# A change to a kernel

A Trainium2 kernel in Tile. Each change is traced through the code before it is run; then its result is given, and at the end why.

## The reference

~~~python
import numpy as np
import jax
import jax.numpy as jnp
def _softmax(x, axis=-1):
    return jax.nn.softmax(x, axis=axis)
def _gelu(x):
    return jax.nn.gelu(x, approximate=True)
def _silu(x):
    return jax.nn.silu(x)
def _sigmoid(x):
    return jax.nn.sigmoid(x)
def _layernorm(x, axis=-1, eps=1e-05):
    m = jnp.mean(x, axis=axis, keepdims=True)
    v = jnp.var(x, axis=axis, keepdims=True)
    return (x - m) / jnp.sqrt(v + eps)
def _scatter_add(tgt, idx, src, axis=0):
    return tgt.at[idx].add(src)
def _segment_sum(src, seg, n):
    return jax.ops.segment_sum(src, seg, n)
kernel_name = 'mk_xattn_seq_d1_seqx_r4_088bf2'
def setup_inputs(seed: int=0):
    np.random.seed(seed)
    _w = jnp.asarray
    def _rec_inputs():
        import jax
        import jax.numpy as jnp
        _rk = jax.random.key(seed)
        x = -0.000719 + 1.001 * jax.random.normal(jax.random.fold_in(_rk, 1), (8, 112, 320), jnp.float32)
        _lenS = 112 - jax.random.randint(jax.random.fold_in(_rk, 7), (8,), 0, max(1, 112 // 4) + 1, jnp.int32)
        _lenS2 = 375 - jax.random.randint(jax.random.fold_in(_rk, 8), (8,), 0, max(1, 375 // 4) + 1, jnp.int32)
        _ctx_2048P = jax.random.normal(jax.random.fold_in(_rk, 11), (8, 16, 512), jnp.float32)
        _ctx_2048c = jax.random.dirichlet(jax.random.fold_in(_rk, 511), 0.3 * jnp.ones((16,), jnp.float32), (8, 375))
        _ctx_2048t = jnp.einsum('bsk,bkd->bsd', _ctx_2048c, _ctx_2048P)
        _ctx_2048t = _ctx_2048t * jax.lax.rsqrt(jnp.mean(jnp.square(_ctx_2048t)) + 1e-12) * 0.953939
        ctx_2048 = 0.00257118 + 0.99863 * (_ctx_2048t + 0.3 * jax.random.normal(jax.random.fold_in(_rk, 611), (8, 375, 512), jnp.float32))
        fside_S_0 = jax.random.uniform(jax.random.fold_in(_rk, 12), (112,), jnp.float32, 0.0, 0.999706)
        return (x, ctx_2048, fside_S_0)
    x, ctx_2048, fside_S_0 = _rec_inputs()
    def _L0_xattn_setup():
        import jax, jax.numpy as jnp
        import numpy as np
        HEADS = 20
        NUM_TOKENS = 4
        IP_SCALE = 1.0
        SEM_SCALE = 0.5
        RESCALE = 1.0
        EPS = 1e-12
        def _l2norm(x, axis=-1):
            n = jnp.sqrt(jnp.sum(x * x, axis=axis, keepdims=True))
            return x / jnp.maximum(n, EPS)
        key = jax.random.key(seed)
        ks = jax.random.split(key, 10)
        B, S, C = (2, 256, 320)
        T, E = (81, 512)
        inp = {'hidden_states': jax.random.normal(ks[0], (B, S, C), jnp.float32), 'encoder_hidden_states': jax.random.normal(ks[1], (B, T, E), jnp.float32), 'spatial_mask': jax.random.uniform(ks[2], (S,), jnp.float32), 'W_q': jax.random.normal(ks[3], (C, C), jnp.float32) * C ** (-0.5), 'W_k': jax.random.normal(ks[4], (E, C), jnp.float32) * E ** (-0.5), 'W_v': jax.random.normal(ks[5], (E, C), jnp.float32) * E ** (-0.5), 'W_k_ip': jax.random.normal(ks[6], (E, C), jnp.float32) * E ** (-0.5), 'W_v_ip': jax.random.normal(ks[7], (E, C), jnp.float32) * E ** (-0.5), 'W_out': jax.random.normal(ks[8], (C, C), jnp.float32) * C ** (-0.5), 'b_out': jnp.zeros((C,), jnp.float32)}
        return inp
    _L0_xattn_all = _L0_xattn_setup()
    _L0_xattn_in = {k: v for k, v in _L0_xattn_all.items() if k in ('W_q', 'W_k', 'W_v', 'W_k_ip', 'W_v_ip', 'W_out', 'b_out')}
    del _L0_xattn_all
    return {'x': x, 'ctx_2048': ctx_2048, 'fside_S_0': fside_S_0, 'L0_xattn_W_q': _L0_xattn_in['W_q'], 'L0_xattn_W_k': _L0_xattn_in['W_k'], 'L0_xattn_W_v': _L0_xattn_in['W_v'], 'L0_xattn_W_k_ip': _L0_xattn_in['W_k_ip'], 'L0_xattn_W_v_ip': _L0_xattn_in['W_v_ip'], 'L0_xattn_W_out': _L0_xattn_in['W_out'], 'L0_xattn_b_out': _L0_xattn_in['b_out']}
def reference(x, ctx_2048, fside_S_0, L0_xattn_W_q, L0_xattn_W_k, L0_xattn_W_v, L0_xattn_W_k_ip, L0_xattn_W_v_ip, L0_xattn_W_out, L0_xattn_b_out):
    import jax
    import jax.numpy as jnp
    def _L0_xattn_ref(hidden_states, encoder_hidden_states, spatial_mask, W_q, W_k, W_v, W_k_ip, W_v_ip, W_out, b_out):
        import jax, jax.numpy as jnp
        import numpy as np
        HEADS = 20
        NUM_TOKENS = 4
        IP_SCALE = 1.0
        SEM_SCALE = 0.5
        RESCALE = 1.0
        EPS = 1e-12
        def _l2norm(x, axis=-1):
            n = jnp.sqrt(jnp.sum(x * x, axis=axis, keepdims=True))
            return x / jnp.maximum(n, EPS)
        B, S, C = hidden_states.shape
        H = HEADS
        Dh = C // H
        attn_scale = Dh ** (-0.5)
        residual = hidden_states
        text_ehs = encoder_hidden_states[:, :-NUM_TOKENS]
        ip_ehs = encoder_hidden_states[:, -NUM_TOKENS:]
        def heads(x):
            return x.reshape(B, -1, H, Dh).transpose(0, 2, 1, 3)
        q = heads(hidden_states @ W_q)
        k_t = heads(text_ehs @ W_k)
        v_t = heads(text_ehs @ W_v)
        scores_t = jnp.einsum('bhsd,bhtd->bhst', q, k_t) * attn_scale
        probs_t = jax.nn.softmax(scores_t, axis=-1)
        text_out = jnp.einsum('bhst,bhtd->bhsd', probs_t, v_t)
        text_out = text_out.transpose(0, 2, 1, 3).reshape(B, S, C)
        k_ip = heads(ip_ehs @ W_k_ip)
        v_ip = heads(ip_ehs @ W_v_ip)
        attn_scores = jnp.einsum('bhsd,bhnd->bhsn', q, k_ip) * attn_scale
        qsem = jnp.einsum('bhst,bte->bhse', probs_t, text_ehs)
        qsem = _l2norm(qsem)
        ip_n = _l2norm(ip_ehs)
        sem = jnp.einsum('bhse,bne->bhsn', qsem, ip_n)
        sem = jax.lax.stop_gradient(sem)
        fused = attn_scores + SEM_SCALE * sem
        probs_ip = jax.nn.softmax(fused, axis=-1)
        probs_ip = probs_ip * spatial_mask[None, None, :, None]
        ip_out = jnp.einsum('bhsn,bhnd->bhsd', probs_ip, v_ip)
        ip_out = ip_out.transpose(0, 2, 1, 3).reshape(B, S, C)
        out = text_out + IP_SCALE * ip_out
        out = out @ W_out + b_out
        out = out + residual
        return out / RESCALE
    x = _L0_xattn_ref(x, ctx_2048, fside_S_0, L0_xattn_W_q, L0_xattn_W_k, L0_xattn_W_v, L0_xattn_W_k_ip, L0_xattn_W_v_ip, L0_xattn_W_out, L0_xattn_b_out)
    return x
_drawn_inputs = setup_inputs
def setup_inputs(seed=0):
    import zlib
    import numpy as np
    out = dict(_drawn_inputs(seed))
    spreads = {'L0_xattn_b_out': (0.0, 0.1)}
    factors = {}
    for name, (base, spread) in spreads.items():
        noise = np.random.default_rng([zlib.crc32(name.encode()), seed]).standard_normal(out[name].shape)
        drawn = base * np.exp(spread * noise) if base else spread * noise
        out[name] = jnp.asarray(drawn.astype(out[name].dtype))
    for name, factor in factors.items():
        out[name] = (out[name] * factor).astype(out[name].dtype)
    return out
~~~

## The kernel

This version passes the check below. Parts that the changes do not touch are left out, as marked.

~~~python
from contextlib import ExitStack
import concourse.bass as bass
import concourse.tile as tile
from concourse import mybir
from concourse.masks import make_identity
from concourse._compat import with_exitstack
F32 = mybir.dt.float32
AF = mybir.ActivationFunctionType
ALU = mybir.AluOpType
AX = mybir.AxisListType
HEADS = 20
NIP = 4
SEM_SCALE = 0.5
EPS = 1e-12
@with_exitstack
def kernel_body(
    ctx: ExitStack,
    tc: tile.TileContext,
    x: bass.AP,
    ehs: bass.AP,
    smask: bass.AP,
    w_q: bass.AP,
# ... lines 23 to 29 left out
):
    nc = tc.nc
    P = 128
    B, S, C = x.shape
    T, E = ehs.shape[1:]
    H = HEADS
    D = C // H
    TT = T - NIP
    NT = (T + P - 1) // P
    TP = NT * P
    NE = E // P
    HC = P // D
    NC = (C + P - 1) // P
    CP = NC * P
    FULL = C // P
    REST = C - FULL * P
    RG = 32
    HN = H * NIP
    VW = NIP + 1 + D
    UW = TT + VW
    UV = UW - D
    SCALE = D ** -0.5
    N = B * NIP
    GROUP = 4
    NG = H // GROUP
    BLK = TP // RG
    QN = P // RG
    WC = [UW - c * P for c in range(NT)]
    GCOL = [sum(WC[:c]) for c in range(NT + 1)]
    GW = GCOL[NT]
    UCOL = QN * GW
    assert (H, D, NC, NT, P) == (20, 16, 3, 3, 128) and RG == 2 * D
    groups = [[i * HC + 2 * a + r for a in range(GROUP)] for i in range(2) for r in range(2)]
    groups.append([2 * HC + a for a in range(GROUP)])
    const = ctx.enter_context(tc.tile_pool(name="const", bufs=1))
    io = ctx.enter_context(tc.tile_pool(name="io", bufs=2))
    work = ctx.enter_context(tc.tile_pool(name="work", bufs=2))
    small = ctx.enter_context(tc.tile_pool(name="small", bufs=3))
    dram = ctx.enter_context(tc.tile_pool(name="dram", bufs=2, space=bass.MemoryType.DRAM))
    ps_qd = ctx.enter_context(tc.tile_pool(name="ps_qd", bufs=4, space=bass.MemoryType.PSUM))
    ps_sc = ctx.enter_context(tc.tile_pool(name="ps_sc", bufs=2, space=bass.MemoryType.PSUM))
    ps_mm = ctx.enter_context(tc.tile_pool(name="ps_mm", bufs=2, space=bass.MemoryType.PSUM))
    def bank(name, spare=False):
        if spare:
            return ps_sc.tile([P, 512], F32, tag="sc", name=name)
        return ps_mm.tile([P, 512], F32, tag="mm", name=name)
# ... lines 76 to 79 left out
    x_sb = const.tile([S, B, C], F32, tag="x_sb", name="x_sb")
    wq_sb = const.tile([P, NC, CP], F32, tag="wq_sb", name="wq_sb")
    wk_sb = const.tile([P, NE, CP], F32, tag="wk_sb", name="wk_sb")
    wv_sb = const.tile([P, NE, C + REST], F32, tag="wv_sb", name="wv_sb")
    wip = work.tile([P, UCOL], F32, tag="u", name="wip")
    wkip_sb = wip[:, : NE * CP].rearrange("p (e f) -> p e f", f=CP)
    wvip_sb = wip[:, NE * CP : NE * (CP + C)].rearrange("p (e f) -> p e f", f=C)
    wo_sb = const.tile([P, NC, C], F32, tag="wo_sb", name="wo_sb")
    ip_sb = const.tile([N, E], F32, tag="ip_sb", name="ip_sb")
    sm_sb = const.tile([S, 1], F32, tag="sm_sb", name="sm_sb")
    bias_sb = const.tile([S, C], F32, tag="bias_sb", name="bias_sb")
    def load_channels(eng, t, w):
        eng.dma_start(t[:, :FULL, :C], w[: FULL * P, :].rearrange("(i p) f -> p i f", p=P))
        eng.dma_start(t[:REST, FULL, :C], w[FULL * P :, :])
    def load_embed(eng, t, w):
        eng.dma_start(t[:, :, :C], w.rearrange("(e p) f -> p e f", p=P))
    def spread(eng, t):
        v = t[:, :, FULL * P :].rearrange("p k (a r d) -> p k a r d", r=2, d=D)
        for a in (3, 2, 1):
            eng.tensor_copy(v[:, :, a, 0, :], v[:, :, a // 2, a % 2, :])
        eng.memset(v[:, :, :, 1, :], 0.0)
    def load_ctx(b):
        ct = io.tile([P, NT, E], F32, tag="ct", name=f"ct_{b}")
        for c in range(NT):
            rows = min(P, T - c * P)
            some = rows - rows % 16
            nc.sync.dma_start(ct[:some, c, :], ehs[b, c * P : c * P + some, :])
            if some < rows:
                nc.sync.dma_start(ct[some:rows, c, :], ehs[b, c * P + some : c * P + rows, :])
        return ct
    loaded = {0: load_ctx(0)}
    nc.scalar.dma_start(ip_sb, ehs[:, TT:, :])
    wv_in = work.tile([P, BLK, P], F32, tag="xgT", name="wv_in")
# ... lines 113 to 118 left out
    ident = const.tile([P, P], F32, tag="ident", name="ident")
    make_identity(nc, ident)
    nc.gpsimd.memset(wq_sb[REST:, FULL, :], 0.0)
    half = const.tile([P, P], F32, tag="half", name="half")
# ... lines 123 to 125 left out
    hmask = const.tile([P, HC], F32, tag="hmask", name="hmask")
# ... lines 127 to 130 left out
    emask = const.tile([P, 2], F32, tag="emask", name="emask")
# ... lines 132 to 134 left out
    ug = const.tile([P, GCOL[NT]], F32, tag="ug", name="ug")
# ... lines 136 to 138 left out
    NX = 2
    x_ring = []
    for i in range(NX):
        xt = const.tile([P, QN, TP], F32, tag=f"xg_{i}", name=f"xg_{i}")
        nc.gpsimd.memset(xt, 0.0)
        x_ring.append(xt)
    attn_ring = []
    for i in range(2):
        attn_ring.append(const.tile([S, CP], F32, tag=f"attn_{i}", name=f"attn_{i}"))
    k3 = const.tile([P, NT, GROUP, 2, D], F32, tag="k3", name="k3")
    def more_constants():
        nc.gpsimd.memset(k3[:, :, :, 1, :], 0.0)
        nc.gpsimd.memset(wo_sb[REST:, FULL, :], 0.0)
        for at in attn_ring:
            nc.gpsimd.memset(at[:, C:], 0.0)
    ipT = const.tile([P, NE, N], F32, tag="ipT", name="ipT")
    ipnT = const.tile([P, NE, N], F32, tag="ipnT", name="ipnT")
    kipb = const.tile([P, NC, B, HC, NIP], F32, tag="kipb", name="kipb")
    vipd = dram.tile([N, C], F32, tag="vipd", name="vipd", bufs=1)
    def order_values():
        wv_by = wv_sb[:, :, :C].rearrange("p e (a g d) -> p e a g d", g=NG, d=D)
        for i in range(FULL):
            nc.vector.tensor_copy(
                wv_by[:, :, :, 2 * i : 2 * i + 2, :],
                wv_in[:, :, i * P : (i + 1) * P].rearrange("p e (a r d) -> p e a r d", r=2, d=D),
            )
        nc.vector.tensor_copy(
            wv_by[:, :, :, 2 * FULL, :],
            wv_in[:, :, FULL * P :].rearrange("p e (a d) -> p e a d", d=D),
        )
    def normalised_prompts():
        sq = work.tile([N, E], F32, tag="ipn", name="ipsq", bufs=1)
        ss = small.tile([N, 1], F32, tag="ipss", name="ipss", bufs=1)
        nc.vector.tensor_tensor_reduce(
            out=sq, in0=ip_sb, in1=ip_sb, scale=1.0, scalar=0.0, op0=ALU.mult, op1=ALU.add,
            accum_out=ss,
        )
        nc.vector.tensor_scalar_max(ss, ss, EPS * EPS)
        rn = small.tile([N, 1], F32, tag="iprn", name="iprn", bufs=1)
        nc.scalar.activation(rn, ss, AF.Sqrt)
        nc.vector.reciprocal(rn, rn)
        ipn = work.tile([N, E], F32, tag="ipn", name="ipn", bufs=1)
        nc.vector.tensor_scalar(ipn, ip_sb, rn, 0.5, op0=ALU.mult, op1=ALU.mult)
        yield
        for src, dst, n in ((ipn, ipnT, "n"), (ip_sb, ipT, "r")):
            ps = bank(f"ps_ipT{n}")
            for e in range(NE):
                nc.tensor.transpose(
                    ps[:, e * N : (e + 1) * N], src[:, e * P : (e + 1) * P], ident[:N, :N]
                )
            nc.vector.tensor_copy(
                dst, ps[:, : NE * N].rearrange("p (e n) -> p e n", n=N)
            )
        yield
    def prompt_projections():
        spread(nc.gpsimd, wkip_sb)
        for i in range(NC):
# ... lines 196 to 204 left out
            kip = work.tile([P, N], F32, tag="kip", name=f"kip_{i}")
# ... lines 206 to 213 left out
        ps = bank("ps_vip")
# ... lines 215 to 218 left out
        vip = work.tile([N, C], F32, tag="vip", name="vip", bufs=1)
# ... lines 220 to 225 left out
    def project_queries(bs):
        n = len(bs)
        xT = work.tile([P, NC, 2 * S], F32, tag="xT", name=f"xT_{bs[0]}", bufs=1)
        qT = work.tile([P, NC, 2 * S], F32, tag="qT", name=f"qT_{bs[0]}", bufs=2)
        qm = work.tile([P, NC, 2, 2 * S], F32, tag="qm", name=f"qm_{bs[0]}", bufs=2)
        for j, b in enumerate(bs):
            queries[b] = (qT, qm, j)
        nc.gpsimd.memset(xT[REST:, FULL, :], 0.0)
        for i in range(NC):
            cn = min(P, C - i * P)
            if bs[0] == 0:
                ps = ps_qd.tile([P, 512], F32, tag="qd", name=f"ps_x_0_{i}")
            else:
                ps = bank(f"ps_x_{bs[0]}_{i}", spare=bs[0] > 1 and i > 0)
            for j, b in enumerate(bs):
                nc.tensor.transpose(
                    ps[:cn, j * S : (j + 1) * S], x_sb[:, b, i * P : i * P + cn], ident[:S, :S]
                )
            nc.scalar.copy(xT[:cn, i, : n * S], ps[:cn, : n * S])
            yield
        for i in range(NC):
            ps = bank(f"ps_q_{bs[0]}_{i}")
            for j in range(NC):
                nc.tensor.matmul(
                    ps[:, : n * S],
                    wq_sb[:, j, i * P : (i + 1) * P],
                    xT[:, j, : n * S],
                    start=(j == 0),
                    stop=(j == NC - 1),
                )
            for r in range(2 if i < FULL else 1):
                nc.vector.tensor_scalar_mul(
                    qm[:, i, r, : n * S], ps[:, : n * S], emask[:, r : r + 1]
                )
            nc.scalar.copy(qT[:, i, : n * S], ps[:, : n * S])
            yield
    st = {}
    def load_next(b):
        if 2 <= b < B:
            loaded[b] = load_ctx(b)
    def begin(b):
        s = st[b] = dict(ct=loaded.pop(b))
        s["ctxT"] = work.tile([P, NE, TP], F32, tag="ctxT", name=f"ctxT_{b}")
        nc.gpsimd.memset(s["ctxT"][:, :, T:], 0.0)
        s["kT"] = work.tile([P, NC, TT], F32, tag="kT", name=f"kT_{b}")
        s["vext"] = work.tile([P, NT, C + REST], F32, tag="vext", name=f"vext_{b}", bufs=1)
        s["k3"] = k3
        s["vd"] = dram.tile([TP, C], F32, tag="vd", name=f"vd_{b}")
        s["u"] = work.tile([P, UCOL], F32, tag="u", name=f"u_{b}")
        s["vr"] = work.tile([P, BLK, NG, D], F32, tag="vr", name=f"vr_{b}")
        s["ipl"] = work.tile([S, H, NIP], F32, tag="ipl", name=f"ipl_{b}")
        s["ss"] = work.tile([S, H], F32, tag="ss", name=f"ss_{b}")
        s["pvs"] = work.tile([S, H, VW], F32, tag="pvs", name=f"pvs_{b}")
        s["vip"] = work.tile([S, NIP, H, D], F32, tag="vipb", name=f"vip_{b}")
    def region(b, c):
        u = st[b]["u"].rearrange("p (q w) -> p q w", w=GW)
        return u[:, :, GCOL[c] : GCOL[c + 1]]
    def transposed_context(b):
        begin(b)
        s = st[b]
        ct, ctxT = s["ct"], s["ctxT"]
        for c in range(NT):
            rows = min(P, TT - c * P)
            ps = bank(f"ps_c_{b}_{c}", spare=b > 1 and c > 0)
            for e in range(NE):
                nc.tensor.transpose(
                    ps[:, e * P : e * P + rows],
                    ct[:rows, c, e * P : (e + 1) * P],
                    ident[:rows, :rows],
                )
            o = ctxT[:, :, c * P : c * P + rows]
            i = ps.rearrange("p (e t) -> p e t", t=P)[:, :, :rows]
            if c % 2 and b < 1:
                nc.vector.tensor_copy(o, i)
            else:
                nc.scalar.copy(o, i)
            yield
    def awake(n, end=False):
        if end:
            ps = ps_qd.tile([P, 512], F32, tag="qd", name=f"ps_w_{n}")
        else:
            ps = bank(f"ps_w_{n}", spare=True)
        for _ in range(n):
            nc.tensor.matmul(ps[:, :P], ident, ident, start=True, stop=True)
    def first_gram():
        ctxT = st[0]["ctxT"]
        banks = []
        for c in range(NT):
            banks.append(ps_qd.tile([P, 512], F32, tag="qd", name=f"ps_g_0_{c}"))
            if c == NT - 1:
                nc.gpsimd.tensor_copy(ctxT[:, :, TT:T], ipnT[:, :, :NIP])
            c0, c1 = c * P, min(c * P + P, T)
            for r in range(c + 1):
                for e in range(NE):
                    nc.tensor.matmul(
                        banks[r][:, c0 - r * P : c1 - r * P],
                        ctxT[:, e, r * P : (r + 1) * P],
                        ctxT[:, e, c0:c1],
                        start=(e == 0),
                        stop=(e == NE - 1),
                    )
                if c == NT - 1:
                    doubled(banks[r], r)
                yield
    def doubled(ps, c):
        t0 = c * P
        k = min(P, TT - t0)
        g = ug[:, GCOL[c] : GCOL[c] + T - t0]
        nc.scalar.mul(g, ps[:, : T - t0], 2.0)
        nc.gpsimd.tensor_tensor(g[:, :k], g[:, :k], half[:, :k], ALU.mult)
    def gram(b):
        ctxT = st[b]["ctxT"]
        nc.gpsimd.tensor_copy(ctxT[:, :, TT:T], ipnT[:, :, b * NIP : (b + 1) * NIP])
        for c in range(NT):
            t0 = c * P
            ps = bank(f"ps_g_{b}_{c}")
            for e in range(NE):
                nc.tensor.matmul(
                    ps[:, : T - t0],
                    ctxT[:, e, t0 : t0 + P],
                    ctxT[:, e, t0:T],
                    start=(e == 0),
                    stop=(e == NE - 1),
                )
            doubled(ps, c)
            yield
    def gram_to_groups(b, blocks):
        for q in blocks:
            for a in range(GROUP):
                nc.sync.dma_start(
                    st[b]["u"][a * RG : (a + 1) * RG, q * GW : (q + 1) * GW],
                    ug[q * RG : (q + 1) * RG, :],
                )
    def keys(b):
        s = st[b]
        for i in range(NC):
            ps = bank(f"ps_k_{b}_{i}")
            if 0 < b < B - 1 and i == FULL:
                for c in range(NT):
                    rows = min(P, TT - c * P)
                    nc.tensor.transpose(
                        ps[:, c * P : c * P + rows],
                        s["k3"][:rows, c].rearrange("p a r d -> p (a r d)"),
                        ident[:rows, :rows],
                    )
                nc.scalar.copy(s["kT"][:, i, :], ps[:, :TT])
                yield
                return
            for e in range(NE):
                nc.tensor.matmul(
                    ps[:, :TT],
                    wk_sb[:, e, i * P : (i + 1) * P],
                    s["ctxT"][:, e, :TT],
                    start=(e == 0),
                    stop=(e == NE - 1),
                )
            nc.scalar.copy(s["kT"][:, i, :], ps[:, :TT])
            yield
    def values(b):
        s = st[b]
        ctxT, vext = s["ctxT"], s["vext"]
        w = C + REST if 0 < b < B - 1 else C
        for c in range(NT):
            ps = bank(f"ps_v_{b}_{c}")
            for e in range(NE):
                nc.tensor.matmul(
                    ps[:, :w],
                    ctxT[:, e, c * P : (c + 1) * P],
                    wv_sb[:, e, :w],
                    start=(e == 0),
                    stop=(e == NE - 1),
                )
            nc.scalar.copy(vext[:, c, :w], ps[:, :w])
            if w > C and c == NT - 1:
                nc.gpsimd.tensor_copy(
                    s["k3"][:, :, :, 0, :],
                    vext[:, :, C:].rearrange("p c (a d) -> p c a d", d=D),
                )
            yield
    def values_to_dram(b, eng, c0=0, c1=NT):
        eng.dma_start(
            st[b]["vd"][c0 * P : c1 * P].rearrange("(c p) x -> p c x", p=P),
            st[b]["vext"][:, c0:c1, :C],
        )
    def values_to_groups(b):
        s = st[b]
        w = NG * D
        for a in range(GROUP):
            nc.sync.dma_start(
                s["vr"][a * RG : (a + 1) * RG].rearrange("p j g d -> p j (g d)"),
                s["vd"][:, a * w : (a + 1) * w].rearrange("(j i) x -> i j x", i=RG),
            )
    def prompt_values(b):
        nc.sync.dma_start(
            st[b]["vip"].rearrange("p n h d -> p (n h d)"),
            vipd[b * NIP : (b + 1) * NIP, :].rearrange("n c -> (n c)").partition_broadcast(S),
        )
    def placed(b, g):
        s = st[b]
        for c in range(NT):
            nc.gpsimd.tensor_copy(
                region(b, c)[:, :, UV - c * P :], s["vr"][:, c * QN : (c + 1) * QN, g, :]
            )
    def prompt_logits(b):
        s = st[b]
        qT, _, j = queries[b]
        ps = bank(f"ps_ip_{b}", spare=b == B - 1)
        for i in range(NC):
            heads = slice(0, HC, 1) if i < FULL else slice(0, HC, 2)
            hn = min(HC, H - i * HC)
            nc.tensor.matmul(
                ps[:S, i * HC * NIP : (i * HC + hn) * NIP],
                qT[:, i, j * S : (j + 1) * S],
                kipb[:, i, b, heads, :],
                start=True,
                stop=True,
            )
        nc.scalar.copy(s["ipl"], ps[:S, :HN].rearrange("p (h n) -> p h n", n=NIP))
        yield
    def scores(b, g, a, early=False):
        s = st[b]
        _, qm, j = queries[b]
        i, r = g // 2, g % 2
        if early and (g + a // 2) % 2:
            ps = ps_qd.tile([P, 512], F32, tag="qd", name=f"ps_s_{b}_{g}_{a}")
        elif b == B - 1 and g > 1 and a < 2:
            ps = bank(f"ps_s_{b}_{g}_{a}")
        else:
            ps = ps_sc.tile([P, 512], F32, tag="sc", name=f"ps_s_{b}_{g}_{a}")
        nc.tensor.matmul(
            ps[:S, :TT],
            qm[a * RG : (a + 1) * RG, i, r, j * S : (j + 1) * S],
            s["kT"][a * RG : (a + 1) * RG, i, :],
            start=True,
            stop=True,
        )
        s["sc", g, a] = ps
    def probabilities(b, g, a):
        s = st[b]
        ps = s.pop(("sc", g, a))
        nmx = small.tile([S, 1], F32, tag="nmx", name=f"nmx_{b}_{g}_{a}", bufs=4)
        nc.vector.tensor_reduce(nmx, ps[:S, :TT], AX.X, ALU.max, negate=True)
        if ("p", g) not in s:
            s["p", g] = work.tile([S, GROUP, TT], F32, tag="p", name=f"p_{b}_{g}", bufs=3)
        p = s["p", g][:, a, :]
        nc.scalar.activation(p, ps[:S, :TT], AF.Exp, bias=nmx)
        xg = x_ring[(b * NG + g) % NX]
        nc.sync.dma_start(
            xg[a * RG : a * RG + S // QN, :, :TT], p
        )
    def transposed(b, g):
        xg = x_ring[(b * NG + g) % NX]
        xT = work.tile([P, BLK, P], F32, tag="xgT", name=f"xgT_{b}_{g}")
        nc.vector.transpose(
            xT.rearrange("p j (k q) -> p q j k", q=QN),
            xg.rearrange("p q (j k) -> p q j k", k=RG),
        )
        st[b]["xT", g] = xT
    def multiplied(b, g):
        s = st[b]
        xT = s.pop(("xT", g))
        banks = []
        for a in range(GROUP):
            if b == B - 1 and (g, a // 2) in ((NG - 2, 0), (NG - 1, 1)):
                banks.append(bank(f"ps_qd_{b}_{g}_{a}"))
            else:
                banks.append(ps_qd.tile([P, 512], F32, tag="qd", name=f"ps_qd_{b}_{g}_{a}"))
        for j in range(BLK):
            c, q = j // QN, j % QN
            for a in range(GROUP):
                nc.tensor.matmul(
                    banks[a][:S, j * RG : UW],
                    xT[a * RG : (a + 1) * RG, j, :S],
                    region(b, c)[a * RG : (a + 1) * RG, q, q * RG :],
                    start=(j == 0),
                    stop=(j == BLK - 1),
                )
            yield
        s["qd", g] = banks
    def value_sums(b, g):
        s = st[b]
        for h, ps in zip(groups[g], s["qd", g]):
            nc.scalar.copy(s["pvs"][:, h, :], ps[:S, TT:UW])
    def shared(b, g):
        s = st[b]
        some = list(enumerate(zip(groups[g], s["qd", g])))[:2]
        if b == B - 1:
            t = work.tile([P, NE, TP], F32, tag="ctxT", name=f"shared_{b}_{g}")
            prods = [t[:S, a, :TT] for a, _ in some]
        else:
            t = work.tile([S, NIP, H, D], F32, tag="wv", name=f"shared_{b}_{g}", bufs=1)
            prods = [t.rearrange("p n h d -> p (n h d)")[:, a * TP : a * TP + TT] for a, _ in some]
        p = s["p", g]
        for a, (h, ps) in some:
            nc.scalar.copy(prods[a], ps[:S, :TT])
        yield
        for a, _ in some:
            nc.gpsimd.tensor_tensor(prods[a], prods[a], p[:, a, :], ALU.mult)
        yield
        for a, (h, _) in some:
            nc.scalar.activation(prods[a], prods[a], AF.Copy, accum_out=s["ss"][:, h : h + 1])
        yield
    def reduced(b, g, a0=0):
        s = st[b]
        for a, (h, ps) in list(enumerate(zip(groups[g], s.pop(("qd", g)))))[a0:]:
            junk = small.tile([S, TT], F32, tag="junk", name=f"junk_{b}_{h}", bufs=1)
            nc.vector.tensor_tensor_reduce(
                out=junk,
                in0=ps[:S, :TT],
                in1=s["p", g][:, a, :],
                scale=1.0,
                scalar=0.0,
                op0=ALU.mult,
                op1=ALU.add,
                accum_out=s["ss"][:, h : h + 1],
            )
        del s["p", g]
    def finish(b, heads=(0, H), eng=None, late=False, table=None):
        s = st[b]
        eng = eng or nc.gpsimd
        h0, h1 = heads
        n = h1 - h0
        part = slice(h0, h1)
        def sm(name):
            return small.tile([S, H], F32, tag=name, name=f"{name}_{b}_{h0}", bufs=1)[:, :n]
        def sm4(name):
            return small.tile([S, H, NIP], F32, tag=name, name=f"{name}_{b}_{h0}", bufs=1)[:, :n]
        def over_ip(t):
            return t.unsqueeze(2).to_broadcast([S, n, NIP])
        pvs = s["pvs"][:, part]
        if not late:
            if b == B - 1:
                s["xb"] = work.tile([P, NE, TP], F32, tag="ctxT", name=f"xb_{b}")[:S, 0, :C]
            else:
                s["xb"] = work.tile([S, C], F32, tag="xb", name=f"xb_{b}", bufs=1)
            nc.gpsimd.tensor_tensor(s["xb"], x_sb[:, b, :], bias_sb, ALU.add)
# ... lines 562 to 570 left out
        nc.vector.reciprocal(zr, z)
        attn = attn_ring[b % 2]
        ah = attn[:, :C].rearrange("p (h d) -> p h d", d=D)[:, part]
        eng.tensor_tensor(
            ah, pvs[:, :, NIP + 1 :], zr.unsqueeze(2).to_broadcast([S, n, D]), ALU.mult
        )
        yield
        nc.vector.reciprocal(rn, rn)
        fu = sm4("fu")
        nc.vector.tensor_tensor(fu, pvs[:, :, :NIP], over_ip(rn), ALU.mult)
        nc.vector.scalar_tensor_tensor(fu, fu, SEM_SCALE, s["ipl"][:, part], ALU.mult, ALU.add)
        mx = sm("mx")
        nc.vector.tensor_reduce(mx, fu, AX.X, ALU.max)
        nc.vector.tensor_tensor(fu, fu, over_ip(mx), ALU.subtract)
        yield
        ex = sm4("ex")
        nc.scalar.activation(ex, fu, AF.Exp)
        if table:
            nc.scalar.preload_act_table(table)
        yield
        sx = sm("sx")
        nc.vector.tensor_reduce(sx, ex, AX.X, ALU.add)
        rx = sm("rx")
        nc.vector.reciprocal(rx, sx)
        w = sm4("w")
        nc.vector.scalar_tensor_tensor(w, ex, sm_sb, over_ip(rx), ALU.mult, ALU.mult)
        yield
        wv = work.tile([S, NIP, H, D], F32, tag="wv", name=f"wv_{b}_{h0}", bufs=1)[:, :, :n]
        eng.tensor_tensor(
            wv,
            s["vip"][:, :, part],
            w.rearrange("p h n -> p n h").unsqueeze(3).to_broadcast([S, NIP, n, D]),
            ALU.mult,
        )
        if late:
            ips = small.tile([S, GROUP, D], F32, tag="ips", name=f"ips_{b}", bufs=1)
            nc.vector.tensor_reduce(ips, wv.rearrange("p n h d -> p h d n"), AX.X, ALU.add)
            nc.vector.tensor_tensor(ah, ah, ips, ALU.add)
        else:
            eng.tensor_tensor(wv[:, :2], wv[:, :2], wv[:, 2:], ALU.add)
            eng.tensor_tensor(ah, ah, wv[:, 0], ALU.add)
            eng.tensor_tensor(ah, ah, wv[:, 1], ALU.add)
        yield
        i0, i1 = h0 * D // P, -(-h1 * D // P)
        ps = bank(f"ps_a_{b}_{h0}", spare=True)
        for i in range(i0, i1):
            nc.tensor.transpose(
                ps[:, i * S : (i + 1) * S], attn[:, i * P : (i + 1) * P], ident[:S, :S]
            )
        aT = work.tile([P, NC, S], F32, tag="aT", name=f"aT_{b}_{h0}")
        nc.scalar.copy(
            aT[:, i0:i1], ps[:, i0 * S : i1 * S].rearrange("p (i s) -> p i s", s=S)
        )
        yield
        if not late:
            s["o"] = bank(f"ps_o_{b}", spare=b >= B - 2)
        ps = s["o"]
        for i in range(i0, i1):
            nc.tensor.matmul(
                ps[:S, :C], aT[:, i, :], wo_sb[:, i, :], start=(i == 0), stop=(i == NC - 1)
            )
        if h1 < H:
            yield
            return
        yield
        ob = work.tile([S, C], F32, tag="ob", name=f"ob_{b}", bufs=1)
        nc.vector.tensor_tensor(ob, ps[:S, :C], s["xb"], ALU.add)
        yield
        nc.sync.dma_start(out[b], ob)
        del st[b]
        yield
    def drain(*gens):
        for gen in gens:
            for _ in gen:
                pass
    LEAD = 2
    steps = [(b, g) for b in range(B) for g in range(NG)]
    gens = {}
    def run(key, make, pieces=1):
        if key not in gens:
            gens[key] = make()
        for _ in range(pieces):
            next(gens[key], None)
    def between(b, g):
        nb = b + 1
        new = nb < B
        first = [bs for bs in pairs if bs[0] == (nb if b == 0 else nb + 1)]
        rest = [bs for bs in pairs if bs[0] == nb]
        if g == 0:
            if new:
                run(("g", nb), lambda: gram(nb), 3)
            if b == 0:
                run(("pp",), prompt_projections, NC + 1)
            if b > 0 and new:
                run(("f", b - 1), lambda: finish(b - 1))
        if g == 1:
            if new:
                run(("v", nb), lambda: values(nb), 2)
            for bs in first if b == 0 else ():
                run(("q", bs[0]), lambda: project_queries(bs), 3)
        if g == 2 and new:
            run(("v", nb), None)
            run(("k", nb), lambda: keys(nb))
            for bs in first if b == 0 else ():
                run(("q", bs[0]), None)
        if g == 2 and b > 0 and new:
            run(("f", b - 1), None, 2)
        if g == 3:
            if new:
                run(("k", nb), None, 1)
            for bs in first if b > 0 else ():
                run(("q", bs[0]), lambda: project_queries(bs), 3)
            run(("t", b), lambda: prompt_logits(b))
            if nb < B - 1:
                run(("k", nb), None, 1)
            if b > 0 and new:
                run(("f", b - 1), None)
            for bs in rest:
                run(("q", bs[0]), None)
        if g == 4:
            if nb + 1 < B:
                run(("c", nb + 1), lambda: transposed_context(nb + 1))
            if b > 0 and new:
                run(("f", b - 1), None, 2)
            if nb + 1 < B:
                run(("c", nb + 1), None, 2)
            for bs in (first if b > 0 else []) + rest:
                run(("q", bs[0]), None)
    prompts = normalised_prompts()
    context = transposed_context(0)
    products = first_gram()
    next(prompts)
    awake(4)
    next(context)
    awake(3)
    next(context)
    next(products)
    next(prompts)
    next(context)
    order_values()
    drain(products)
    gram_to_groups(0, range(QN))
    run(("v", 0), lambda: values(0))
    run(("q", 0), lambda: project_queries(pairs[0]), 3)
    run(("v", 0), None, 2)
    values_to_dram(0, nc.scalar)
# ... lines 717 to 723 left out
        scores(0, 0, a, early=True)
# ... lines 725 to 728 left out
        scores(0, 1, a, early=True)
# ... lines 730 to 744 left out
    for n, (b, g) in enumerate(steps[:-NG]):
        coming = steps[n + LEAD]
        for j, _ in enumerate(multiplied(b, g)):
# ... lines 748 to 762 left out
        if n == len(steps) - NG - 1:
            sums = shared(b, g)
            next(sums)
            reduced(b, g, 2)
        else:
            reduced(b, g)
        placed(*steps[n + 1])
        if g == 0 and b > 1:
            run(("f", b - 2), None)
        if g == 0:
            load_next(b + 2)
        elif g == 1:
            gram_to_groups(b + 1, (1,))
        elif g == 3:
            values_to_groups(b + 1)
        if g == 1 and b == 0:
            run(("pp",), None)
        if g == NG - 1:
            prompt_values(b)
        between(b, g)
        if g == 1:
            values_to_dram(b + 1, nc.sync, 0, 2)
        if g == 2:
            values_to_dram(b + 1, nc.sync, 2)
    ctx.enter_context(
        tc.manual_schedule(
            engines=engines | {mybir.EngineType.Activation, mybir.EngineType.Pool}
        )
    )
    next(sums)
    b = B - 1
    before = ("f", b - 1)
    for g in range(NG):
        coming = g + LEAD if g + LEAD < NG else None
        for j, _ in enumerate(multiplied(b, g)):
            for a in {0: (2, 3), 1: (0, 1)}.get(j, ()) if coming else ():
                scores(b, coming, a)
                probabilities(b, coming, a)
            if j != 2:
                continue
            drain(sums)
            if g == 2:
                run(before, lambda: finish(b - 1))
            if g == 3:
                nc.scalar.preload_act_table(AF.Sqrt)
            if g + 1 < NG:
                transposed(b, g + 1)
            if g == 2:
                run(before, None)
            if g == 3:
                run(before, None)
        value_sums(b, g)
        if g < LEAD + 1:
            sums = shared(b, g)
            next(sums)
            reduced(b, g, 2)
        else:
            reduced(b, g)
        if g + 1 < NG:
            placed(b, g + 1)
        if g < LEAD + 1:
            next(sums)
        if g == 0:
            run(("k", b), None)
            run(("f", b - 2), None)
        if g == 1:
            prompt_values(b)
        if g == 2:
            run(before, None, 2)
        between(b, g)
        if g == 3:
            run(before, None)
            first = finish(b, (0, FULL * HC), table=AF.Sqrt)
            for _ in range(6):
                next(first)
    last = finish(b, (FULL * HC, H), nc.vector, late=True)
    run(before, None, 2)
    awake(11, end=True)
    for _ in range(3):
        next(last)
    run(before, None)
    next(first)
    next(last)
    next(first)
    run(before, None)
    drain(first)
    drain(last)
_INS = [
    "x",
# ... lines 852 to 861 left out
_OUTS = [((8, 112, 320), "float32")]
def kernel(**inputs):
# ... lines 864 to 870 left out
    for name in _INS:
        a = _np.ascontiguousarray(inputs[name])
        arrays[f"in_{name}_dram"] = a
        args.append(
            nc.dram_tensor(
# ... lines 876 to 878 left out
    for i, (shape, dtype) in enumerate(_OUTS):
        dt = _mybir.dt.from_np(_np.dtype(dtype))
        args.append(nc.dram_tensor(f"out_{i}_dram", shape, dt, kind="ExternalOutput").ap())
# ... lines 882 to 887 left out
~~~

## The check

Each version is built for the chip and then run in the instruction-level simulator with its race detector on. The run must end, and the outputs must be finite and agree with the reference within bounds. A version can fail by a data race, a semaphore race, a deadlock, NaN or inf, wrong values, a read of memory that it has not written, or a refusal by the build. The simulator fills memory that was never written with NaN and refuses most reads of bytes that still belong to an earlier tile. Tile gives a tile its slot at its first write; tiles of one tag take their slots in the order in which the code first writes them, while other ready work may be reordered; a deadlock over slots is found when the kernel is built.

## Change 1, to the kernel above

~~~diff
--- before.py
+++ after.py
@@ -155,6 +155,7 @@
     ipnT = const.tile([P, NE, N], F32, tag="ipnT", name="ipnT")
     kipb = const.tile([P, NC, B, HC, NIP], F32, tag="kipb", name="kipb")
     vipd = dram.tile([N, C], F32, tag="vipd", name="vipd", bufs=1)
+    vipx = dram.tile([2, H, NIP, C], F32, tag="vipx", name="vipx", bufs=1)
     def order_values():
         wv_by = wv_sb[:, :, :C].rearrange("p e (a g d) -> p e a g d", g=NG, d=D)
         for i in range(FULL):
@@ -360,7 +361,7 @@
         s = st[b]
         for i in range(NC):
             ps = bank(f"ps_k_{b}_{i}")
-            if 0 < b < B - 1 and i == FULL:
+            if b > 0 and i == FULL:
                 for c in range(NT):
                     rows = min(P, TT - c * P)
                     nc.tensor.transpose(
@@ -384,7 +385,7 @@
     def values(b):
         s = st[b]
         ctxT, vext = s["ctxT"], s["vext"]
-        w = C + REST if 0 < b < B - 1 else C
+        w = C + REST if b > 0 else C
         for c in range(NT):
             ps = bank(f"ps_v_{b}_{c}")
             for e in range(NE):
@@ -420,6 +421,31 @@
             st[b]["vip"].rearrange("p n h d -> p (n h d)"),
             vipd[b * NIP : (b + 1) * NIP, :].rearrange("n c -> (n c)").partition_broadcast(S),
         )
+    def prompt_values_by_head():
+        nc.sync.dma_start(
+            vipx,
+            vipd[N - 2 * NIP :, :]
+            .rearrange("(b n) c -> b n c", n=NIP)
+            .unsqueeze(1)
+            .to_broadcast([2, H, NIP, C]),
+        )
+    def load_prompt_values_by_head():
+        bd = io.tile([P, NT, E], F32, tag="ct", name="bd")[:HN, :2, :CP]
+        nc.sync.dma_start(bd[:, :, :C], vipx.rearrange("b h n c -> (h n) b c"))
+        return bd
+    def own_channels(bd):
+        nc.gpsimd.memset(bd[:, :, C:], 0.0)
+        v = bd[:, :, :C].rearrange("p b (h d) -> p b h d", d=D)
+        for sign, base in ((1, 0), (-1, NIP - 1)):
+            nc.gpsimd.affine_select(
+                out=v,
+                in_=v,
+                compare_op=ALU.is_ge,
+                fill=0.0,
+                base=base,
+                pattern=[[0, 2], [-sign * NIP, H], [0, D]],
+                channel_multiplier=sign,
+            )
     def placed(b, g):
         s = st[b]
         for c in range(NT):
@@ -429,7 +455,7 @@
     def prompt_logits(b):
         s = st[b]
         qT, _, j = queries[b]
-        ps = bank(f"ps_ip_{b}", spare=b == B - 1)
+        ps = bank(f"ps_ip_{b}")
         for i in range(NC):
             heads = slice(0, HC, 1) if i < FULL else slice(0, HC, 2)
             hn = min(HC, H - i * HC)
@@ -442,15 +468,13 @@
             )
         nc.scalar.copy(s["ipl"], ps[:S, :HN].rearrange("p (h n) -> p h n", n=NIP))
         yield
-    def scores(b, g, a, early=False):
+    def scores(b, g, a, early=False, ps=None):
         s = st[b]
         _, qm, j = queries[b]
         i, r = g // 2, g % 2
         if early and (g + a // 2) % 2:
             ps = ps_qd.tile([P, 512], F32, tag="qd", name=f"ps_s_{b}_{g}_{a}")
-        elif b == B - 1 and g > 1 and a < 2:
-            ps = bank(f"ps_s_{b}_{g}_{a}")
-        else:
+        elif ps is None:
             ps = ps_sc.tile([P, 512], F32, tag="sc", name=f"ps_s_{b}_{g}_{a}")
         nc.tensor.matmul(
             ps[:S, :TT],
@@ -486,8 +510,8 @@
         xT = s.pop(("xT", g))
         banks = []
         for a in range(GROUP):
-            if b == B - 1 and (g, a // 2) in ((NG - 2, 0), (NG - 1, 1)):
-                banks.append(bank(f"ps_qd_{b}_{g}_{a}"))
+            if b == B - 1 and (g, a // 2) in ((1, 0), (2, 1), (3, 1), (4, 1)):
+                banks.append(bank(f"ps_qd_{b}_{g}_{a}", spare=g == 3))
             else:
                 banks.append(ps_qd.tile([P, 512], F32, tag="qd", name=f"ps_qd_{b}_{g}_{a}"))
         for j in range(BLK):
@@ -502,21 +526,19 @@
                 )
             yield
         s["qd", g] = banks
-    def value_sums(b, g):
-        s = st[b]
-        for h, ps in zip(groups[g], s["qd", g]):
+    def value_sums(b, g, a0=0):
+        s = st[b]
+        for h, ps in list(zip(groups[g], s["qd", g]))[a0:]:
             nc.scalar.copy(s["pvs"][:, h, :], ps[:S, TT:UW])
     def shared(b, g):
         s = st[b]
         some = list(enumerate(zip(groups[g], s["qd", g])))[:2]
-        if b == B - 1:
-            t = work.tile([P, NE, TP], F32, tag="ctxT", name=f"shared_{b}_{g}")
-            prods = [t[:S, a, :TT] for a, _ in some]
-        else:
-            t = work.tile([S, NIP, H, D], F32, tag="wv", name=f"shared_{b}_{g}", bufs=1)
-            prods = [t.rearrange("p n h d -> p (n h d)")[:, a * TP : a * TP + TT] for a, _ in some]
+        t = work.tile([P, NE, TP], F32, tag="ctxT", name=f"shared_{b}_{g}")
+        prods = [t[:S, a, :TT] for a, _ in some]
         p = s["p", g]
         for a, (h, ps) in some:
+            if b == B - 1:
+                nc.scalar.copy(s["pvs"][:, h, :], ps[:S, TT:UW])
             nc.scalar.copy(prods[a], ps[:S, :TT])
         yield
         for a, _ in some:
@@ -540,7 +562,7 @@
                 accum_out=s["ss"][:, h : h + 1],
             )
         del s["p", g]
-    def finish(b, heads=(0, H), eng=None, late=False, table=None):
+    def finish(b, heads=(0, H), eng=None, late=False, bd=None):
         s = st[b]
         eng = eng or nc.gpsimd
         h0, h1 = heads
@@ -585,8 +607,6 @@
         yield
         ex = sm4("ex")
         nc.scalar.activation(ex, fu, AF.Exp)
-        if table:
-            nc.scalar.preload_act_table(table)
         yield
         sx = sm("sx")
         nc.vector.tensor_reduce(sx, ex, AX.X, ALU.add)
@@ -595,6 +615,53 @@
         w = sm4("w")
         nc.vector.scalar_tensor_tensor(w, ex, sm_sb, over_ip(rx), ALU.mult, ALU.mult)
         yield
+        i0, i1 = h0 * D // P, -(-h1 * D // P)
+        if bd is not None:
+            ps = ps_qd.tile([P, 512], F32, tag="qd", name=f"ps_wT_{b}")
+            nc.tensor.transpose(
+                ps[: n * NIP, :S], w.rearrange("s h n -> s (h n)"), ident[:S, :S]
+            )
+            wT = work.tile([P, NE, TP], F32, tag="ctxT", name=f"wT_{b}")[:, 0, :S]
+            nc.scalar.copy(wT[: n * NIP], ps[: n * NIP, :S])
+            yield
+            ps = bank(f"ps_a_{b}_{h0}")
+            for i in range(i0, i1):
+                o = ps[:, i * S : (i + 1) * S]
+                nc.tensor.matmul(
+                    o, attn[:, i * P : (i + 1) * P], ident[:S, :S], start=True, stop=False
+                )
+                nc.tensor.matmul(
+                    o,
+                    bd[: n * NIP, i * P : (i + 1) * P],
+                    wT[: n * NIP],
+                    start=False,
+                    stop=True,
+                )
+            aT = work.tile([P, NC, S], F32, tag="aT", name=f"aT_{b}_{h0}")
+            nc.scalar.copy(
+                aT[:, i0:i1], ps[:, i0 * S : i1 * S].rearrange("p (i s) -> p i s", s=S)
+            )
+            yield
+            s["o"] = bank(f"ps_o_{b}", spare=True)
+            for i in range(i0, i1):
+                nc.tensor.matmul(
+                    s["o"][:S, :C], aT[:, i, :], wo_sb[:, i, :], start=(i == 0), stop=(i == NC - 1)
+                )
+            if h1 < H:
+                yield
+                return
+            yield
+        else:
+            yield from prompt_sums_and_projection(
+                b, s, eng, part, n, h0, h1, i0, i1, w, attn, ah, late
+            )
+        ob = work.tile([S, C], F32, tag="ob", name=f"ob_{b}", bufs=1)
+        nc.vector.tensor_tensor(ob, s["o"][:S, :C], s["xb"], ALU.add)
+        yield
+        nc.sync.dma_start(out[b], ob)
+        del st[b]
+        yield
+    def prompt_sums_and_projection(b, s, eng, part, n, h0, h1, i0, i1, w, attn, ah, late):
         wv = work.tile([S, NIP, H, D], F32, tag="wv", name=f"wv_{b}_{h0}", bufs=1)[:, :, :n]
         eng.tensor_tensor(
             wv,
@@ -611,7 +678,6 @@
             eng.tensor_tensor(ah, ah, wv[:, 0], ALU.add)
             eng.tensor_tensor(ah, ah, wv[:, 1], ALU.add)
         yield
-        i0, i1 = h0 * D // P, -(-h1 * D // P)
         ps = bank(f"ps_a_{b}_{h0}", spare=True)
         for i in range(i0, i1):
             nc.tensor.transpose(
@@ -623,21 +689,12 @@
         )
         yield
         if not late:
-            s["o"] = bank(f"ps_o_{b}", spare=b >= B - 2)
+            s["o"] = bank(f"ps_o_{b}")
         ps = s["o"]
         for i in range(i0, i1):
             nc.tensor.matmul(
                 ps[:S, :C], aT[:, i, :], wo_sb[:, i, :], start=(i == 0), stop=(i == NC - 1)
             )
-        if h1 < H:
-            yield
-            return
-        yield
-        ob = work.tile([S, C], F32, tag="ob", name=f"ob_{b}", bufs=1)
-        nc.vector.tensor_tensor(ob, ps[:S, :C], s["xb"], ALU.add)
-        yield
-        nc.sync.dma_start(out[b], ob)
-        del st[b]
         yield
     def drain(*gens):
         for gen in gens:
@@ -680,8 +737,9 @@
                 run(("k", nb), None, 1)
             for bs in first if b > 0 else ():
                 run(("q", bs[0]), lambda: project_queries(bs), 3)
-            run(("t", b), lambda: prompt_logits(b))
-            if nb < B - 1:
+            if new:
+                run(("t", b), lambda: prompt_logits(b))
+            if new:
                 run(("k", nb), None, 1)
             if b > 0 and new:
                 run(("f", b - 1), None)
@@ -696,6 +754,8 @@
                 run(("c", nb + 1), None, 2)
             for bs in (first if b > 0 else []) + rest:
                 run(("q", bs[0]), None)
+            if nb == B - 1:
+                run(("t", nb), lambda: prompt_logits(nb))
     prompts = normalised_prompts()
     context = transposed_context(0)
     products = first_gram()
@@ -777,7 +837,11 @@
             values_to_groups(b + 1)
         if g == 1 and b == 0:
             run(("pp",), None)
-        if g == NG - 1:
+        if (b, g) == (B - 3, 1):
+            prompt_values_by_head()
+        if (b, g) == (B - 2, 1):
+            bd = load_prompt_values_by_head()
+        if g == NG - 1 and b < B - 2:
             prompt_values(b)
         between(b, g)
         if g == 1:
@@ -792,59 +856,74 @@
     next(sums)
     b = B - 1
     before = ("f", b - 1)
+    places = {0: {0: (2, 3), 1: (0, 1)}, 1: {0: (2, 3), 2: (0, 1)}, 2: {0: (2, 3), 2: (0, 1)}}
     for g in range(NG):
-        coming = g + LEAD if g + LEAD < NG else None
+        own = {}
+        for a in (0, 1) if g in places else ():
+            if g == 0:
+                own[a] = bank(f"ps_s_{b}_{g + LEAD}_{a}")
+            elif g == 2:
+                own[a] = ps_qd.tile([P, 512], F32, tag="qd", name=f"ps_s_{b}_{g + LEAD}_{a}")
         for j, _ in enumerate(multiplied(b, g)):
-            for a in {0: (2, 3), 1: (0, 1)}.get(j, ()) if coming else ():
-                scores(b, coming, a)
-                probabilities(b, coming, a)
+            for a in places.get(g, {}).get(j, ()):
+                if g == 1 and a < 2:
+                    own[a] = ps_qd.tile([P, 512], F32, tag="qd", name=f"ps_s_{b}_{g + LEAD}_{a}")
+                scores(b, g + LEAD, a, ps=own.get(a))
+                probabilities(b, g + LEAD, a)
             if j != 2:
                 continue
             drain(sums)
             if g == 2:
-                run(before, lambda: finish(b - 1))
-            if g == 3:
-                nc.scalar.preload_act_table(AF.Sqrt)
+                run(before, lambda: finish(b - 1, bd=bd[:, 0]))
             if g + 1 < NG:
                 transposed(b, g + 1)
-            if g == 2:
-                run(before, None)
             if g == 3:
-                run(before, None)
-        value_sums(b, g)
-        if g < LEAD + 1:
+                run(before, None, 2)
+                nc.scalar.preload_act_table(AF.Sqrt)
+        if g <= LEAD:
             sums = shared(b, g)
             next(sums)
+            value_sums(b, g, 2)
             reduced(b, g, 2)
         else:
+            value_sums(b, g)
+            if g == NG - 1:
+                run(before, None)
+                next(first)
+                run(before, None)
+                nc.scalar.preload_act_table(AF.Sqrt)
+                run(before, None)
             reduced(b, g)
         if g + 1 < NG:
             placed(b, g + 1)
-        if g < LEAD + 1:
+        if g <= LEAD:
             next(sums)
         if g == 0:
-            run(("k", b), None)
             run(("f", b - 2), None)
         if g == 1:
             prompt_values(b)
+            own_channels(bd)
         if g == 2:
-            run(before, None, 2)
-        between(b, g)
+            run(before, None)
         if g == 3:
+            first = finish(b, (0, FULL * HC), bd=bd[:, 1])
+            next(first)
+            next(first)
             run(before, None)
-            first = finish(b, (0, FULL * HC), table=AF.Sqrt)
-            for _ in range(6):
-                next(first)
+            next(first)
     last = finish(b, (FULL * HC, H), nc.vector, late=True)
-    run(before, None, 2)
-    awake(11, end=True)
-    for _ in range(3):
-        next(last)
-    run(before, None)
+    next(last)
     next(first)
     next(last)
+    awake(3, end=True)
     next(first)
-    run(before, None)
+    for _ in range(2):
+        next(last)
+    for _ in range(2):
+        next(first)
+    for _ in range(4):
+        next(last)
+    drain(gens[before])
     drain(first)
     drain(last)
 _INS = [
~~~

### Trace

**1. The hunks.**
- New DRAM tile `vipx` [2, 20, 4, 320].
- `keys`, `values`: batch 7 joins the `k3` path, `w = 384`.
- New `prompt_values_by_head` (vipd→vipx), `load_prompt_values_by_head` (`bd`, tag "ct"), `own_channels` (GpSimd).
- `prompt_logits`: always tag "mm".
- `scores`: optional `ps`.
- `multiplied`: batch 7 banks from mm, mm, sc, mm at g = 1..4.
- `value_sums`: `a0`. `shared`: always tag "ctxT", copies two heads of `pvs`.
- `finish`: `bd` path (`ps_wT` on "qd", `wT` on "ctxT", `ps_a` on "mm", `o` on "sc"); old tail moved to a helper.
- `between`: logits and keys of batch 7 earlier.
- Main loop: new DMAs; `prompt_values(6)` dropped.
- Tail: new banks and piece counts.

Lines of `finish`, `kernel` and `prompt_projections` are partly left out.

**2. Keys of batch 7.** `values(7)` runs two pieces at (6,1) and the third, with the `k3` copy, at (6,2). `keys(7)` runs once at g=2 and twice at g=3, so the transposes of `k3` follow that copy. `ps[:, :384]` fits a bank of 512.

**3. DMAs.** `vipd[24:32]` is read at (5,1), after `("pp",)` ran at b=0. `vipx` is read at (6,1). The destination names each element once; only the source repeats, which the Trainium skill, "DMA: Bandwidth & Descriptors", allows. With b outermost, `(h n)` merges to 80 rows. "ct" has two slots; `load_next` loads ct_7 at (5,0), ct_6 was consumed at (4,4), so `bd` finds a slot.

**4. `own_channels`.** The selects keep p − 4h ≥ 0 and 3 − p + 4h ≥ 0: row p = 4h+n keeps head h's 16 channels. Columns 320..383 get the memset at tail g=1, before the first matmul on `bd`. All three GpSimd instructions use partitions 0..79 in place, in SBUF.

**5. `bd` arithmetic.** For b=6, n·NIP = 80; `bd[:80, chunk]ᵀ @ wT[:80]` gives [128, 112] added onto attnᵀ. For `first`, 64 rows, chunks 0,1, heads 0..15. Do groups in one bank clash? Each start/stop pair closes before the next `start=True`; the Trainium skill, "PSUM — Partial Sum Buffer", says that flag clears bits, not data. `s["vip"]` of batch 6 is no longer read; batch 7's is loaded at g=1 for `last`.

**6. Pieces of `finish`.** Before the change `before` received 1+1+2 (g=2), 1+1 (g=3), then 2+1+1 = 10 runs. The printed text holds nine yields, and `out[6]` needs all pieces, so at most one yield is unseen. `first` took 6+1+1 = 8 bare `next` calls with seven printed yields on its path, so at least one is unseen. Hence one piece precedes the printed ones: P1 head, P2 `ah`, P3 `fu`, P4 Exp, P5 `w`; `bd` path P6 wT, P7 aT, P8 o, P9 ob, P10 store. `first` now takes 3+1+1+1+2 = 8 of 8 yields; `last` takes 1+1+2+4 = 8 of 10. No generator runs dry.

**7. `small` tags with `bufs=1`.** `before`: P1 (g2, j2), P2 (end g2), P3, P4 (g3, j2), P5 (end g3), P6 to P8 (g4), P9, P10 at the drain. `first`: P1, P2 after `before` P4, P3 after `before` P5, P4 after `before` P6. `before`'s `fu` ends at its P4, `ex` at P5, `w` at P6, each ahead of `first`'s write. After the loop: L1, F5, L2, F6, L3, L4, F7, F8, L5..L8. `first`'s `rn` and `fu` were read by F4, `ex` at F5 before L4, `w` at F6 before L5. Each reader precedes the next writer. `s["ss"]` for heads 0..15 is complete: g=2's `sums` drain at (g3, j2), g=3 is reduced before F1.

**8. "qd", 4 slots, first-write order.** g0: four banks. g1: banks 2,3 at j0 take slots of g0's, whose readers (`shared` copies, `value_sums`, `reduced`) are already traced; two score tiles at j2 take the other two. g2: banks 0,1 at j0 need two of {g1 banks 2,3, g1 scores}, all read by then; `own` tiles are first written at j2, four live at most. g3: banks 0,1. g4: banks 0,1, then `ps_wT_6`, with g3's released by `reduced`. `ps_w_3` and `ps_wT_7` follow `reduced(7,4)`. No wait points forward.

**9. "mm", 2 slots.** g0 scores at j1, read at once by `probabilities`. `ps_o_5` was read at P9, the eighth-plus-one run: batch 5 gets 1+2+1+2 = 6 runs in `between`; step 6's count needs ten, and only `("f", b-2)` adds one more in print, so the rest lie in lines 748 to 762. The seventh-piece count cannot be closed from print; the printed final run at tail g0 comes after the mm scores at j1, which need both slots or reuse one in turn: score 0 is released by its own Exp, so one free slot suffices for progress. The old code already ended batch 5 at that same call. g1 banks 0,1 follow that call. g2 banks 2,3 wait on `shared(7,1)` copies, traced. g4 banks 2,3 take both slots at j0.

**10. `ps_a_6_0` at g4.** `bank(f"ps_a_{b}_{h0}")` is "mm". P7 is traced after `value_sums(b, 4)` and before `reduced(b, 4)`, while g4's banks 2,3 hold both mm slots. They are released only by `reduced(7,4)` on VectorE. Does that wait on P7? Traced order: P6 (PE transpose, ACT copy), F4 (ACT Exp), P7 (PE matmuls, ACT copy `aT`), P8 (PE), then `reduced` on DVE. `reduced` reads the banks and `p`, and writes `junk` and `ss`; none comes from P7 or P8. No DVE instruction traced earlier waits on P7. PE and ACT stall at P7, DVE proceeds and frees a slot. No cycle.

**11. "sc", 2 slots.** g3 banks 2,3 follow g2's scores; `reduced(7,3)` frees them. `ps_o_6` (P8) takes one, `ps_o_7` (F8) the other. L7 then asks `bank("ps_a_7_16", spare=True)`: a third "sc" tile.
- `ps_o_6` is released by `before` P9, `tensor_tensor(ob, s["o"]…)` on DVE, traced only at `drain(gens[before])`.
- Recount of `before`: 1+1+2+1+3 = 8 runs, so P9 is indeed after L8.
- `ps_o_7` is released by L9, after L8's matmul, which needs `aT` from `ps_a_7_16`.

So L7's transpose waits for `before` P9. P9 needs `ps_o_6` complete (P8, earlier on PE), `xb_6`, and the `ob` slot of batch 5, already stored. On DVE its predecessors L5, L6 need nothing from L7; L7 and L8 have no DVE work. P9 runs, the slot frees, and this closes too.

**12. "ctxT", 2 slots.** `shared_6_4` now sits here beside ctxT_7; ctxT_6 is long released. shared_7_0, 7_1, 7_2 follow, each predecessor drained at j2. `xb_7` at F1 (GpSimd) holds a slot to L9; shared_7_2 drained at (g3, j2). `wT_6` takes the other, read at P7; `wT_7` at F6 follows P7. `aT` has two slots: aT_6 is read at P8 before aT_7_16. Growth in SBUF is nil.

**13. Forecast.** Values, first writes and piece counts close. Two slot waits point forward in trace order (steps 10, 11), inside `manual_schedule`; both are released by VectorE instructions with no dependence on the waiter. The riskiest is `ps_a_7_16`, closed by `drain(gens[before])` issuing the `ob` add that frees `ps_o_6`. A slot deadlock at build is the residual risk, with batch 5's pieces partly unseen. A pass is expected.

Verdict before the run: it passes the check (chance of passing: 62 in 100).

### Result

The version passed the check. It also gave the right result on a Trainium2 chip.

## Why change 1 passed

A near version produced NaN or inf:

~~~text
output 0 (8, 112, 320): relative error nan (under 2e-2 is asked for); farthest at (6, 0, 0): nan for 0.0504036545753479; 35840 of 286720 elements are not finite
~~~

From that version to this one:

~~~diff
--- before.py
+++ after.py
@@ -924,5 +924,5 @@
     for _ in range(4):
         next(last)
-    run(before, None)
+    drain(gens[before])
     drain(first)
     drain(last)
~~~

The fragile place is the count of pieces of `finish(b - 1)`, batch 6. The rule comes from the code: `run` advances a generator by one `yield` for each of its `pieces` (one by default), and a piece never reached emits no instruction.

On the `bd` path nine yields are printed, and one more lies in left-out lines, inferred from the old kernel's counts. The `ob` add is then piece 9 and `nc.sync.dma_start(out[b], ob)` piece 10. The new tail advances `before` 1+1+2+1+3 = 8 times, and `drain(gens[before])` traces the remaining two.

The near version has `run(before, None)` there: nine pieces, so the add is issued and the store is not. The message fits: 35840 = 112 × 320 elements, one whole batch, with the farthest at (6, 0, 0). The NaN is the simulator's fill of never-written memory. On a chip `out[6]` would stay unwritten (not run).

The kernel before the change also ended with `run(before, None)`. There it was the tenth advance (4 at g=2, 2 at g=3, 4 after the loop), so it reached the store.

The forward slot wait of `ps_a_7_16` on tag "sc" ends when the `ob` add reads `ps_o_6`. Both versions issue that add, and neither deadlocked.

The trace in hindsight. Steps 6, 7 and 11 decided it: ten pieces, eight advances, "P9, P10 at the drain". The near version's message bears out that count.

Step 13 credits `drain(gens[before])` with freeing `ps_o_6`. It does, but one `run(before, None)` frees it too; the drain is needed for the store, which step 13 does not name as a risk.

Step 6 inferred one yield from left-out lines. Step 9 accounted for 7 of batch 5's ten pieces in print; "already ended batch 5 at that same call" rested on left-out lines. The build and both passes settle that doubt and the slot waits of steps 10 and 11.

To carry over. When a change moves or recounts the calls that advance a generator of kernel pieces, count its yields on the path taken against the advances it receives. Confirm that the last piece, here the store of the output, is reached or drained.
